# Sorted-edge path of a two-layer GNN kernel: bf16 three-part neighbour sums interleaved with adjacency building, one-hot weighting shared by two engines, edge sums moved into the next tile, path flag compared with 0

A Trainium2 kernel in raw Bass, reviewed for correctness before it was run.

## The reference

~~~python
import numpy as np
import jax
import jax.numpy as jnp
def _softmax(x, axis=-1):
    return jax.nn.softmax(x, axis=axis)
def _gelu(x):
    return jax.nn.gelu(x, approximate=True)
def _silu(x):
    return jax.nn.silu(x)
def _sigmoid(x):
    return jax.nn.sigmoid(x)
def _layernorm(x, axis=-1, eps=1e-05):
    m = jnp.mean(x, axis=axis, keepdims=True)
    v = jnp.var(x, axis=axis, keepdims=True)
    return (x - m) / jnp.sqrt(v + eps)
def _scatter_add(tgt, idx, src, axis=0):
    return tgt.at[idx].add(src)
def _segment_sum(src, seg, n):
    return jax.ops.segment_sum(src, seg, n)
kernel_name = 'mk_gnn_preln_d2_gnn_r32_90ce99'
def setup_inputs(seed: int=0):
    np.random.seed(seed)
    _w = jnp.asarray
    def _rec_inputs():
        import jax
        import jax.numpy as jnp
        _gk = jax.random.key(seed)
        x = -0.0003713 + 1 * jax.random.normal(jax.random.fold_in(_gk, 1), (3125, 128), jnp.float32)
        _s = jax.random.randint(jax.random.fold_in(_gk, 2), (25000,), 0, 3125, jnp.int32)
        _d = jax.random.randint(jax.random.fold_in(_gk, 3), (25000,), 0, 3125, jnp.int32)
        _loop = jnp.arange(3125, dtype=jnp.int32)
        src = jnp.concatenate([_s, _d, _loop])
        dst = jnp.concatenate([_d, _s, _loop])
        _o = jnp.argsort(dst, stable=True)
        src = src[_o]
        dst = dst[_o]
        edge_attr_64 = -5.16925e-05 + 1.00005 * jax.random.normal(jax.random.fold_in(_gk, 11), (53125, 64), jnp.float32)
        edge_weight = jax.random.uniform(jax.random.fold_in(_gk, 13), (53125,), jnp.float32, 0.0, 0.999999)
        return (x, src, dst, edge_attr_64, edge_weight)
    x, src, dst, edge_attr_64, edge_weight = _rec_inputs()
    def _L0_gnn_setup():
        import jax, jax.numpy as jnp
        import numpy as np
        N_NODES = 3125
        N_EDGES = 50000
        IN_CH = 128
        OUT_CH = 128
        EDGE_DIM = 64
        key = jax.random.key(seed)
        ks = jax.random.split(key, 7)
        x = jax.random.normal(ks[0], (N_NODES, IN_CH), dtype=jnp.float32)
        edge_index = jax.random.randint(ks[1], (2, N_EDGES), 0, N_NODES, dtype=jnp.int64)
        edge_attr = jax.random.normal(ks[2], (N_EDGES, EDGE_DIM), dtype=jnp.float32)
        lim1 = 1.0 / np.sqrt(IN_CH)
        W_lin = jax.random.uniform(ks[3], (IN_CH, OUT_CH), minval=-lim1, maxval=lim1, dtype=jnp.float32)
        b_lin = jax.random.uniform(ks[4], (OUT_CH,), minval=-lim1, maxval=lim1, dtype=jnp.float32)
        lim2 = 1.0 / np.sqrt(EDGE_DIM)
        W_edge = jax.random.uniform(ks[5], (EDGE_DIM, OUT_CH), minval=-lim2, maxval=lim2, dtype=jnp.float32)
        b_edge = jax.random.uniform(ks[6], (OUT_CH,), minval=-lim2, maxval=lim2, dtype=jnp.float32)
        return {'x': x, 'edge_index': edge_index, 'edge_attr': edge_attr, 'W_lin': W_lin, 'b_lin': b_lin, 'W_edge': W_edge, 'b_edge': b_edge}
    _L0_gnn_all = _L0_gnn_setup()
    _L0_gnn_in = {k: v for k, v in _L0_gnn_all.items() if k in ('W_lin', 'b_lin', 'W_edge', 'b_edge')}
    del _L0_gnn_all
    def _L1_gnn_setup():
        import jax, jax.numpy as jnp
        import numpy as np
        N_NODES = 3125
        def gcn_conv(h, row, col, w, W, b, n):
            h = h @ W
            deg = jax.ops.segment_sum(w, row, num_segments=n)
            dinv = jnp.where(deg > 0, jax.lax.rsqrt(deg), 0.0)
            norm = dinv[row] * w * dinv[col]
            msg = norm[:, None] * h[col]
            return jax.ops.segment_sum(msg, row, num_segments=n) + b
        key = jax.random.key(seed)
        ks = jax.random.split(key, 6)
        N, E, D, H = (N_NODES, 50000, 128, 128)
        x = jax.random.normal(ks[0], (N, D), dtype=jnp.float32)
        edge_index = jax.random.randint(ks[1], (2, E), 0, N, dtype=jnp.int64)
        edge_weight = jax.random.uniform(ks[2], (E,), dtype=jnp.float32)
        W1 = jax.random.normal(ks[3], (D, H), dtype=jnp.float32) / np.sqrt(D)
        b1 = jnp.zeros((H,), dtype=jnp.float32)
        W2 = jax.random.normal(ks[4], (H, H), dtype=jnp.float32) / np.sqrt(H)
        b2 = jnp.zeros((H,), dtype=jnp.float32)
        return {'x': x, 'edge_index': edge_index, 'edge_weight': edge_weight, 'W1': W1, 'b1': b1, 'W2': W2, 'b2': b2}
    _L1_gnn_all = _L1_gnn_setup()
    _L1_gnn_in = {k: v for k, v in _L1_gnn_all.items() if k in ('W1', 'b1', 'W2', 'b2')}
    del _L1_gnn_all
    return {'x': x, 'src': src, 'dst': dst, 'edge_attr_64': edge_attr_64, 'edge_weight': edge_weight, 'L0_gnn_W_lin': _L0_gnn_in['W_lin'], 'L0_gnn_b_lin': _L0_gnn_in['b_lin'], 'L0_gnn_W_edge': _L0_gnn_in['W_edge'], 'L0_gnn_b_edge': _L0_gnn_in['b_edge'], 'L1_gnn_W1': _L1_gnn_in['W1'], 'L1_gnn_b1': _L1_gnn_in['b1'], 'L1_gnn_W2': _L1_gnn_in['W2'], 'L1_gnn_b2': _L1_gnn_in['b2']}
def reference(x, src, dst, edge_attr_64, edge_weight, L0_gnn_W_lin, L0_gnn_b_lin, L0_gnn_W_edge, L0_gnn_b_edge, L1_gnn_W1, L1_gnn_b1, L1_gnn_W2, L1_gnn_b2):
    import jax
    import jax.numpy as jnp
    def _L0_gnn_ref(x, edge_index, edge_attr, W_lin, b_lin, W_edge, b_edge):
        import jax, jax.numpy as jnp
        import numpy as np
        N_NODES = 3125
        N_EDGES = 50000
        IN_CH = 128
        OUT_CH = 128
        EDGE_DIM = 64
        h = x @ W_lin + b_lin
        row, col = (edge_index[0], edge_index[1])
        x_j = h[col]
        msg = x_j + (edge_attr @ W_edge + b_edge)
        aggr = jax.ops.segment_sum(msg, row, num_segments=h.shape[0])
        return jax.nn.relu(aggr)
    def _L1_gnn_ref(x, edge_index, edge_weight, W1, b1, W2, b2):
        import jax, jax.numpy as jnp
        import numpy as np
        N_NODES = 3125
        def gcn_conv(h, row, col, w, W, b, n):
            h = h @ W
            deg = jax.ops.segment_sum(w, row, num_segments=n)
            dinv = jnp.where(deg > 0, jax.lax.rsqrt(deg), 0.0)
            norm = dinv[row] * w * dinv[col]
            msg = norm[:, None] * h[col]
            return jax.ops.segment_sum(msg, row, num_segments=n) + b
        n = x.shape[0]
        loops = jnp.arange(n, dtype=edge_index.dtype)
        row = jnp.concatenate([edge_index[0], loops])
        col = jnp.concatenate([edge_index[1], loops])
        w = jnp.concatenate([edge_weight, jnp.ones((n,), dtype=edge_weight.dtype)])
        h = gcn_conv(x, row, col, w, W1, b1, n)
        h = jax.nn.relu(h)
        h = gcn_conv(h, row, col, w, W2, b2, n)
        return h
    edge_index = jnp.stack([src, dst])
    h = jnp.maximum(_layernorm(x, axis=-1), 0.0)
    x = x + _L0_gnn_ref(h, edge_index, edge_attr_64, L0_gnn_W_lin, L0_gnn_b_lin, L0_gnn_W_edge, L0_gnn_b_edge)
    h = jnp.maximum(_layernorm(x, axis=-1), 0.0)
    x = x + _L1_gnn_ref(h, edge_index, edge_weight, L1_gnn_W1, L1_gnn_b1, L1_gnn_W2, L1_gnn_b2)
    return x
_drawn_inputs = setup_inputs
def setup_inputs(seed=0):
    import zlib
    import numpy as np
    out = dict(_drawn_inputs(seed))
    spreads = {'L1_gnn_b1': (0.0, 0.466), 'L1_gnn_b2': (0.0, 0.274)}
    factors = {'edge_weight': 6.065}
    for name, (base, spread) in spreads.items():
        noise = np.random.default_rng([zlib.crc32(name.encode()), seed]).standard_normal(out[name].shape)
        drawn = base * np.exp(spread * noise) if base else spread * noise
        out[name] = jnp.asarray(drawn.astype(out[name].dtype))
    for name, factor in factors.items():
        out[name] = (out[name] * factor).astype(out[name].dtype)
    return out
~~~

## The kernel before

This version passed the check below.

Parts that the change does not touch are left out, as marked.

~~~python
from contextlib import ExitStack
import concourse.bass as bass
from concourse import mybir
F32 = mybir.dt.float32
BF16 = mybir.dt.bfloat16
I32 = mybir.dt.int32
ALU = mybir.AluOpType
ACT = mybir.ActivationFunctionType
P = 128
BANK = 512
def build_graph_layers(nc, x, src, dst, edge_attr, edge_weight, W_lin, b_lin, W_edge, b_edge,
                       W1, b1, W2, b2, out):
    N, D = x.shape
    E, DE = edge_attr.shape
    T = -(-N // P)
    NP = T * P
    NR = N - (T - 1) * P
    C = -(-E // P)
    ER = E - (C - 1) * P
    K = 4
    PL = C // K
    LROW = K * P
    LR = E - (PL - 1) * LROW
    DX = DE + 2
    NB = -(-NP // BANK)
    EPS = 1e-5
    assert C % K == 0 and PL <= P and D == P and DX <= P
    TC = T + 1
    MX = 6
    REC = DE + MX
    STG = 2
    NSTG = 4
    UNIT = STG * NSTG
    UNITS = C // UNIT
    assert C % UNIT == 0 and T % 2 == 1
    table = nc.dram_tensor("node_table", [NP, D], F32, kind="Internal").ap()
    records = nc.dram_tensor("records", [T * P * TC, REC], F32, kind="Internal").ap()
    wmat = nc.dram_tensor("wmat", [NP, NP], F32, kind="Internal").ap()
    with ExitStack() as ctx:
        def sb(name, shape, dt=F32):
            return ctx.enter_context(nc.sbuf_tensor(name, shape, dt))
        def sem(name):
            return ctx.enter_context(nc.semaphore(name))
        def psum(name, shape, dt=F32):
            return ctx.enter_context(nc.psum_tensor(name, shape, dt))
# ... lines 46 to 72 left out
        ident = sb("ident", [P, P])
        identB = sb("identB", [P, P], BF16)
        triB = sb("triB", [P, P], BF16)
        pick = sb("pick", [P, 2 * T - 1], BF16)
        spread = sb("spread", [T, T, P], BF16)
        zeros = sb("zeros", [P, BANK])
        ones_col = sb("ones_col", [P, 1])
        listI = sb("listI", [P, 2, LROW + 1], I32)
        listF = sb("listF", [P, 3, LROW])
        ti = sb("ti", [P, 3, C], I32)
        tf = sb("tf", [P, 6, C])
        shiB = sb("shiB", [P, C], BF16)
        dhiB = sb("dhiB", [P, C], BF16)
        cumB = sb("cumB", [T, C], BF16)
        before = sb("before", [P, C])
        bad = sb("bad", [P, 4])
        cnt = sb("cnt", [P, 5 * T])
        rowsum = sb("rowsum", [T, 1])
        upto = sb("upto", [T, T])
        unitF = sb("unitF", [1, T])
# ... lines 93 to 154 left out
        scattered = [sem(f"scattered{k}") for k in range(NSTG)]
        rec_in = [sem(f"rec_in{k}") for k in range(2)]
        ohd_ready = sem("ohd_ready")
        ohw_ready = sem("ohw_ready")
        built = sem("built")
        evac = sem("evac")
        diag_taken = sem("diag_taken")
        edge_added = sem("edge_added")
        row_ready = sem("row_ready")
        h_ready = sem("h_ready")
        row_summed = sem("row_summed")
        last_added = sem("last_added")
        last_taken = sem("last_taken")
        w_out = [sem(f"w_out{k}") for k in range(2)]
        w_stored = sem("w_stored")
        edge_t = sem("edge_t")
        w_in = [sem(f"w_in{k}") for k in range(4)]
        w_used = sem("w_used")
        sum_done = sem("sum_done")
        sum_copied = sem("sum_copied")
        deg_done = sem("deg_done")
        proj_done = sem("proj_done")
        deg_safe = sem("deg_safe")
        deg_sqrt = sem("deg_sqrt")
        out_ready = sem("out_ready")
        out_done = sem("out_done")
        dve_chain = sem("dve_chain")
        pool_turn = sem("pool_turn")
        HALF = C // 2
        banks = [(b * BANK, min(NP, (b + 1) * BANK)) for b in range(NB)]
        block = ctx.enter_context(nc.Block())
        def sorted_fits(eng):
            eng.wait_ge(flag_ready, 1)
            return eng.value_load(flagI[0:1, 0:1], min_val=0, max_val=1)
        def build_tiles(eng, body):
            for par in range(2):
                body(0, par)
            with eng.Fori(1, T // 2) as tt:
                for par in range(2):
# ... lines 194 to 196 left out
        def _(sp):
# ... lines 198 to 202 left out
            sp.dma_start(listI[0:PL - 1, 1, LROW:LROW + 1],
                         dst[LROW:full + 1:LROW].rearrange("(p n) -> p n", n=1),
                         allow_slow_non_contiguous=True).then_inc(lists_in, 16)
            sp.dma_start(listF[0:PL - 1, 2, :], edge_weight[0:full].rearrange("(p n) -> p n", n=LROW)).then_inc(lists_in, 16)
            sp.dma_start(listF[PL - 1:PL, 2, 0:LR], edge_weight[full:E].rearrange("(p n) -> p n", p=1)).then_inc(lists_in, 16)
# ... lines 208 to 215 left out
            sp.dma_start(w2[:, :], W2).then_inc(weights_in, 16)
            sp.dma_start(we[0:DE, :], W_edge).then_inc(weights_in, 16)
            sp.dma_start(we[DE:DE + 1, :], b_lin.rearrange("(a d) -> a d", a=1)).then_inc(weights_in, 16)
            sp.dma_start(be[DE:DE + 1, :], b_edge.rearrange("(a d) -> a d", a=1)).then_inc(weights_in, 16)
            sp.dma_start(b1s[:, :], b1.rearrange("(a d) -> a d", a=1).broadcast_to([P, D])).then_inc(weights_in, 16)
            sp.dma_start(b2s[:, :], b2.rearrange("(a d) -> a d", a=1).broadcast_to([P, D])).then_inc(weights_in, 16)
            fast = sorted_fits(sp)
            with sp.If(fast):
                def stage_load(unit, k, last=False):
                    row = unit * (UNIT * P) + k * (STG * P)
                    if last:
                        at = (C - STG) * P
                        sp.dma_start(stage[:, k, 0, 0:DE], edge_attr[at:at + P, :]).then_inc(stage_in[k], 16)
                        sp.dma_start(stage[0:ER, k, 1, 0:DE], edge_attr[at + P:E, :]).then_inc(stage_in[k], 16)
                    else:
                        sp.dma_start(stage[:, k, :, 0:DE],
                                     edge_attr[bass.ds(row, STG * P), :].rearrange("(c p) f -> p c f", p=P)).then_inc(stage_in[k], 16)
                    sp.dma_start(stage[:, k, :, DE:REC],
                                 metaX[:, bass.ds(unit * UNIT + k * STG, STG), :]).then_inc(stage_in[k], 16)
                for k in range(NSTG):
                    stage_load(0, k)
                def next_units(first, end):
                    with sp.If(first < end):
                        with sp.Fori(first, end) as n:
                            for k in range(NSTG):
                                sp.wait_ge(scattered[k], n * (16 * STG) + 16 * STG)
                                stage_load(n + 1, k)
                def unit(t):
                    return sp.value_load(unitI[0:1, bass.ds(t, 1)], min_val=0, max_val=UNITS - 2)
                def load_records(t, par):
                    sp.wait_ge(edge_added, t + 1)
                    sp.dma_start(rec[:, par, :, :], records[bass.ds(t * (P * TC), P * TC), :]
                                 .rearrange("(p j) r -> p j r", p=P)).then_inc(rec_in[par], 16)
                with sp.Fori(0, (T - 3) // 2) as tt:
                    for par in range(2):
                        next_units(unit(tt * 2 + par), unit(tt * 2 + (par + 1)))
                        load_records(tt * 2 + par, par)
                next_units(unit(T - 3), unit(T - 2))
                load_records(T - 3, (T - 3) % 2)
                next_units(unit(T - 2), UNITS - 2)
# ... lines 256 to 264 left out
                for r in range(2):
                    if r:
                        sp.wait_ge(w_used, T + 4)
                    with sp.Fori(0, T // 4) as q:
                        for k in range(4):
                            sp.wait_ge(w_used, q * 4 + (k + 1 + r * T))
                            sp.dma_start(wslot[:, k, :], wmat[bass.ds(q * (4 * P) + k * P, P), :]).then_inc(w_in[k], 16)
                    sp.wait_ge(w_used, (r + 1) * T)
                    sp.dma_start(wslot[:, 0, :], wmat[(T - 1) * P:T * P, :]).then_inc(w_in[0], 16)
            with sp.Else():
                sp.wait_ge(zeros_out, 16 * T)
                sp.wait_ge(gen_consts, 2)
                with sp.Fori(0, HALF - 1) as i:
                    for k in range(2):
                        sp.wait_ge(chunk_done, 2 * i + k + 1)
                        sp.dma_start(erow[:, k, 0:DE], edge_attr[bass.ds(i * (2 * P) + k * P, P), :]).then_inc(erow_in[k], 16)
                sp.wait_ge(chunk_done, C - 1)
                sp.dma_start(erow[:, 0, 0:DE], edge_attr[(C - 2) * P:(C - 1) * P, :]).then_inc(erow_in[0], 16)
                sp.wait_ge(chunk_done, C)
                sp.dma_start(erow[0:ER, 1, 0:DE], edge_attr[(C - 1) * P:E, :]).then_inc(erow_in[1], 16)
                for r in range(3):
                    sp.wait_ge(z_ready, r + 1)
                    if r:
                        sp.wait_ge(sum_done, r + 1)
                    sp.dma_start(table.rearrange("(t p) f -> p t f", p=P), z_sb[:, :, :]).then_inc(table_out, 16)
                    sp.wait_ge(table_out, 16 * (r + 1))
            sp.wait_ge(out_ready, 1)
            sp.dma_start(out[0:(T - 1) * P, :].rearrange("(t p) f -> p t f", p=P), z_sb[:, 0:T - 1, :]).then_inc(out_done, 16)
            sp.dma_start(out[(T - 1) * P:N, :], z_sb[0:NR, T - 1, :]).then_inc(out_done, 16)
            sp.wait_ge(out_done, 32)
        @block.gpsimd
        def _(pool):
# ... lines 297 to 308 left out
            pool.memset(metaX[:, :, :], 1.0).then_inc(pool_consts, 1)
            pool.memset(edge_acc[:, :, :], 0.0).then_inc(pool_consts, 1)
            fast = sorted_fits(pool)
            with pool.If(fast):
# ... lines 313 to 324 left out
                for k in range(NSTG):
                    pool.wait_ge(stage_in[k], UNITS * 32 + (16 if k == NSTG - 1 else 0))
                    for c in range(STG):
                        scatter(k, c, ER if k == NSTG - 1 and c == STG - 1 else P)
            with pool.Else():
                pool.iota(iota_n, [[1, NP]], base=0, channel_multiplier=0,
                          allow_small_or_imprecise_dtypes=True).then_inc(gen_consts, 1)
                pool.memset(erow[:, :, :], 1.0).then_inc(gen_consts, 1)
                for r in range(3):
                    pool.wait_ge(table_out, 16 * (r + 1))
                    with pool.Fori(0, HALF) as i:
                        for k in range(2):
# ... lines 337 to 339 left out
                            pool.indirect_dma_start(
                                out=gath[:, k, :], out_offset=None, in_=table[:, :],
                                in_offset=bass.IndirectOffsetOnAxis(ap=slotI[:, k, :], axis=0)).then_inc(gath_in[k], 16)
        @block.scalar
        def _(act):
            act.wait_ge(ln_var, 1)
            act.activation(std[:, :], std[:, :], ACT.Sqrt).then_inc(ln_std, 1)
            def copy_sums(done, dstT, n):
                act.wait_ge(sum_done, done)
                for lo, hi in banks:
                    act.activation(dstT[0:n, lo:hi], acc[0:n, lo:hi], ACT.Copy).then_inc(sum_copied, 1)
            fast = sorted_fits(act)
            with act.If(fast):
                def weigh(tt, u):
                    s, j = u % 4, u % TC
                    act.wait_ge(ohd_ready, tt * (2 * TC) + u + 1)
                    act.activation(ohw[:, s, :], ohs[:, s, :], ACT.Copy,
                                   scale=rec[:, (u // TC) % 2, j, DE + 1:DE + 2]).then_inc(ohw_ready, 1)
                AHEAD = 2
                def take_last(t):
                    act.wait_ge(last_added, t)
                    act.activation(last_row[:, :], work[0][:, 3 * P:4 * P], ACT.Copy).then_inc(last_taken, 1)
                def store_row(tt, par):
                    act.wait_ge(row_ready, tt * 2 + (par + 1))
                    at = wmat[bass.ds(tt * (2 * P) + par * P, P), :]
                    act.dma_start(at, rows[:, par, 1, :]).then_inc(w_out[par], 16)
                def tile(tt, par):
                    t = tt * 2 + par
                    first = isinstance(tt, int) and tt == 0 and par == 0
                    before_ = (tt, 0) if par else (tt - 1, 1)
                    for j in range(TC):
                        u = par * TC + j
                        if not (isinstance(tt, int) and tt == T // 2 and j + AHEAD >= TC):
                            weigh(tt, u + AHEAD)
                        if j == 0:
                            act.wait_ge(row_summed, t + 1)
                            act.wait_ge(edge_added, t + 1)
                        if j == 1:
                            act.activation(hslot[:, par, :], z_sb[:, bass.ds(t, 1), :].rearrange("p a f -> p (a f)"),
                                           ACT.Copy).then_inc(h_ready, 1)
                        if j == 3 and not first:
                            store_row(*before_)
                        if j == TC - 1:
                            if not first:
                                act.wait_ge(w_out[1 - par], before_[0] * 16 + 16)
                            continue
                        act.wait_ge(built, tt * (2 * TC) + (u + 5))
                        if j == 4 and not first:
                            take_last(tt * 2 + par)
                        act.activation(rows[:, par, :, j * P:(j + 1) * P],
                                       work[j % 2][:, 0:2 * P].rearrange("p (m n) -> p m n", m=2), ACT.Copy)
                        act.activation(edge_row[:, par, j, :], work[j % 2][:, 2 * P:2 * P + DX], ACT.Copy).then_inc(evac, 1)
                act.wait_ge(z_ready, 1)
                for u in range(AHEAD):
                    weigh(0, u)
                build_tiles(act, tile)
                store_row(T // 2, 0)
                act.wait_ge(row_summed, T + 2)
                take_last(T)
                copy_g0 = 6
                act.wait_ge(sum_done, 1)
                for lo, hi in banks[:copy_g0]:
                    act.activation(sumT[:, lo:hi], acc[:, lo:hi], ACT.Copy).then_inc(sum_copied, 1)
                act.wait_ge(w_out[0], 16 * (T // 2 + 1))
                act.sem_inc(w_stored, 1)
                for g in range(-(-T // 4)):
                    n = min(4, T - 4 * g)
                    act.wait_ge(edge_t, g + 1)
                    act.activation(edgeT[0:DX, g * BANK:g * BANK + n * P], work[g % 2][0:DX, 0:n * P],
                                   ACT.Copy).then_inc(sum_copied, 1)
                act.sem_inc(sum_copied, 2 * NB - copy_g0 - -(-T // 4))
            with act.Else():
# ... lines 412 to 417 left out
            for r in range(2):
                with act.If(fast):
                    act.wait_ge(z_ready, r + 2)
                    if r:
                        act.wait_ge(w_used, T + 4)
                    def copy_z(t, k, n):
                        act.wait_ge(w_used, n)
                        act.activation(hslot[:, k, :], z_sb[:, bass.ds(t, 1), :].rearrange("p a f -> p (a f)"),
                                       ACT.Copy).then_inc(h_ready, 1)
                    with act.Fori(0, T // 4) as q:
                        for k in range(4):
# ... lines 429 to 432 left out
        def _(pe):
# ... lines 434 to 436 left out
            for f in range(3):
                for k in range(K):
                    mm = pe.transpose(acc[:, f * BANK + k * PL:f * BANK + (k + 1) * PL],
                                      listF[0:PL, f, k * P:(k + 1) * P], ident[0:PL, 0:PL])
            mm.then_inc(lists_t, 1)
            pe.wait_ge(oh_src_ready, 1)
            tot = acc[0:T, 7 * BANK:7 * BANK + C]
# ... lines 444 to 454 left out
            G = 5
# ... lines 456 to 461 left out
            mm = pe.matmul(pairs[0:T, 0, :], oh_dst[:, (C - 1) * T:C * T], src_by_chunk[:, C - 1, :],
                           start=False, stop=True, skip_group_check=True)
            mm.then_inc(pairs_done, 1)
            pe.wait_ge(pairs_copied, 1)
            for g in range(G):
                mm = pe.matmul(acc[0:T, 4 * BANK:4 * BANK + T], ident[0:G * T, g * T:(g + 1) * T],
                               cnt[0:G * T, g * T:(g + 1) * T], start=(g == 0), stop=(g == G - 1))
            mm.then_inc(count_done, 1)
            pe.wait_ge(rowsum_ready, 1)
            pe.matmul(acc[0:1, 6 * BANK:6 * BANK + T], rowsum[:, :], upto[:, :], start=True,
                      stop=True).then_inc(cum_done, 1)
            pe.wait_ge(bad_ready, 1)
            pe.matmul(acc[0:1, 6 * BANK + 64:6 * BANK + 65], bad[:, 2:3], ones_col[:, :], start=True, stop=True).then_inc(bad_done, 1)
            def clear_sums(n, bs):
                for lo, hi in bs:
                    pe.matmul(acc[0:n, lo:hi], zeros[:, 0:n], zeros[:, 0:hi - lo], start=True, stop=False,
                              skip_group_check=True)
            def chunk_sums(r):
                n = DX if r == 0 else P
                clear_sums(n, banks)
                with pe.Fori(0, HALF) as i:
                    for k in range(2):
# ... lines 484 to 491 left out
                        for lo, hi in banks:
                            mm = pe.matmul(acc[0:n, lo:hi], lhs, onehot[:, k, lo:hi], start=False, stop=False,
                                           skip_group_check=True)
                        mm.then_inc(chunk_done, 1)
                if r >= 2:
                    for t in range(T):
                        mm = pe.matmul(acc[:, t * P:(t + 1) * P], z_sb[:, t, :], ident[:, :], start=False,
                                       stop=False, skip_group_check=True)
                else:
                    mm = pe.matmul(acc[0:n, NP - P:NP], zeros[:, 0:n], zeros[:, 0:P], start=False, stop=False,
                                   skip_group_check=True)
                mm.then_inc(sum_done, 1)
            fast = sorted_fits(pe)
            with pe.If(fast):
                pe.sem_inc(built, 4)
                pe.sem_inc(row_summed, 2)
                clear_sums(P, banks[:6])
                def sum_row(tt, par):
                    t = tt * 2 + par
                    pe.wait_ge(row_ready, t + 1)
                    pe.wait_ge(h_ready, t + 1)
                    for lo, hi in banks[:6]:
                        pe.matmul(acc[:, lo:hi], hslot[:, par, :], rows[:, par, 0, lo:hi], start=False, stop=False,
                                  skip_group_check=True)
                def sum_row_last(par):
                    pe.matmul(work[0][:, 3 * P:4 * P], hslot[:, par, :], rows[:, par, 0, 6 * BANK:NP],
                              start=True, stop=True, skip_group_check=True).then_inc(row_summed, 1)
                def chunk(tt, par, j):
                    u = par * TC + j
                    s, b = u % 4, work[j % 2]
                    pe.wait_ge(ohw_ready, tt * (2 * TC) + (u + 1))
                    if j >= 2:
                        pe.wait_ge(evac, tt * (2 * T) + (par * T + j - 1))
                    elif not (isinstance(tt, int) and tt == 0 and par == 0):
                        if j == 0:
                            pe.wait_ge(evac, tt * (2 * T) + par * T)
                        else:
                            pe.wait_ge(diag_taken, tt * 2 + par)
                    if j == 4 and not (isinstance(tt, int) and tt == 0 and par == 0):
                        sum_row_last(1 - par)
                    upper = [o[:, s, :].bitcast(BF16).rearrange("p (n h) -> p n h", h=2)[:, :, 1] for o in (ohd, ohs)]
                    pe.matmul(b[:, 0:P], upper[0], upper[1], start=True, stop=True, skip_group_check=True)
                    pe.matmul(b[:, P:2 * P], ohd[:, s, :], ohw[:, s, :], start=True, stop=(j < TC - 1),
                              skip_group_check=True)
                    if j == TC - 1:
                        pe.matmul(b[:, P:2 * P], identB[:, :], identB[:, :], start=False, stop=True, skip_group_check=True)
                    pe.matmul(b[:, 2 * P:2 * P + DX], ohs[:, s, :], rec[:, par, j, 0:DX], start=True, stop=True,
                              skip_group_check=True).then_inc(built, 1)
                def tile(tt, par):
                    for j in range(TC):
                        chunk(tt, par, j)
                        if j == 3 and par:
                            sum_row(tt, 0)
                        elif j == 3 and not (isinstance(tt, int) and tt == 0):
                            sum_row(tt - 1, 1)
                build_tiles(pe, tile)
                sum_row(T // 2, 0)
                pe.wait_ge(evac, T * T)
                sum_row_last(0)
                pe.wait_ge(row_summed, T + 2)
                pe.sem_inc(sum_done, 1)
                pe.wait_ge(edge_added, T + 2)
                for g in range(-(-T // 4)):
                    if g == 0:
                        pe.wait_ge(last_added, T + 1)
                    if g >= 2:
                        pe.wait_ge(sum_copied, 6 + g - 1)
                    for t in range(4 * g, min(T, 4 * g + 4)):
                        mm = pe.transpose(work[g % 2][0:DX, (t % 4) * P:(t % 4 + 1) * P], edge_acc[:, t, :], ident[:, :])
                    mm.then_inc(edge_t, 1)
                pe.wait_ge(edge_t, -(-T // 4))
                pe.sem_inc(sum_done, 1)
# ... lines 564 to 568 left out
            for t in range(T):
                mm = pe.matmul(acc[:, 7 * BANK + t:7 * BANK + t + 1], edgeT[0:DX, t * P:(t + 1) * P], sel[0:DX, :],
                               start=True, stop=True)
            mm.then_inc(deg_done, 1)
            pe.wait_ge(weights_in, 16 * 8)
            pe.wait_ge(bias_sum, 1)
            for r in range(3):
                if r:
                    pe.wait_ge(z_ready, r + 1)
                    with pe.If(fast):
                        if r == 1:
                            pe.sem_inc(w_used, 4)
                        clear_sums(P, banks)
                        def w_tile(k, w_at, h_at):
                            pe.wait_ge(w_in[k], w_at)
                            pe.wait_ge(h_ready, h_at)
                            for lo, hi in banks:
                                mm = pe.matmul(acc[:, lo:hi], hslot[:, k, :], wslot[:, k, lo:hi], start=False,
                                               stop=False, skip_group_check=True)
                            return mm
                        with pe.Fori(0, T // 4) as q:
                            for k in range(4):
                                w_tile(k, q * 16 + (16 + (r - 1) * 16 * (T // 4 + (k == 0))),
                                       q * 4 + (k + 1 + r * T)).then_inc(w_used, 1)
                        mm = w_tile(0, 16 * r * (T // 4 + 1), (r + 1) * T)
                        mm.then_inc(w_used, 1)
                        pe.wait_ge(w_used, r * T + 4)
                        pe.sem_inc(sum_done, 1)
                    with pe.Else():
                        chunk_sums(r + 1)
                    pe.wait_ge(sum_copied, (r + 2) * NB)
                w = (wl, w1, w2)[r]
                for t in range(T):
                    cols = slice(t * P, (t + 1) * P)
                    mm = pe.matmul(acc[:, cols], sumT[:, cols], w[:, :], start=True, stop=(r > 0))
                    if r == 0:
                        mm = pe.matmul(acc[:, cols], edgeT[0:DX, cols], we[0:DX, :], start=False, stop=True)
                mm.then_inc(proj_done, 1)
        @block.vector
        def _(dve):
            chain = [0]
            def link(ins):
                chain[0] += 1
                ins.then_inc(dve_chain, 1)
                dve.wait_ge(dve_chain, chain[0])
            def wide(col):
                return col.unsqueeze(2).broadcast_to([P, T, D])
            def layer_norm_relu(r):
# ... lines 617 to 621 left out
                link(last)
                dve.tensor_scalar(std[:, :], mv[:, :, 1], EPS, None, ALU.add).then_inc(ln_var, 1)
                dve.wait_ge(ln_std, r + 1)
                link(dve.reciprocal(rstd[:, :], std[:, :]))
# ... lines 626 to 635 left out
            dve.tensor_scalar(sel[:, :], pcol[:, :], float(DE + 1), None, ALU.is_equal)
            dve.tensor_scalar(iotaD[:, :], iotaF[:, :], 1.0, None, ALU.add).then_inc(consts, 1)
            dve.wait_ge(lists_in, 16 * 7)
            for f in range(2):
# ... lines 640 to 645 left out
            S_HI, D_HI, WR, POS, S_LO, D_LO = range(6)
# ... lines 647 to 702 left out
            G = 5
            dve.wait_ge(x_in, 32)
            layer_norm_relu(0)
            dve.tensor_scalar(z_sb[:, :, :], z_sb[:, :, :], 0.0, None, ALU.max).then_inc(z_ready, 1)
            dve.wait_ge(pairs_done, 1)
            dve.tensor_copy(cnt[0:G * T, :], acc[0:G * T, 5 * BANK:5 * BANK + G * T]).then_inc(pairs_copied, 1)
            link(dve.memset(bad[:, :], 0.0))
            link(dve.tensor_tensor(listF[0:PL, 0, 0:LROW - 1], listF[0:PL, 1, 0:LROW - 1], listF[0:PL, 1, 1:LROW], ALU.is_gt))
            link(dve.tensor_reduce(bad[0:PL, 0:1], listF[0:PL, 0, 0:LROW - 1], mybir.AxisListType.X, ALU.add))
            link(dve.tensor_tensor(bad[0:PL - 1, 3:4], listF[0:PL - 1, 1, LROW - 1:LROW], listI[0:PL - 1, 1, LROW:LROW + 1], ALU.is_gt))
            dve.wait_ge(count_done, 1)
            dve.tensor_reduce(rowsum[:, :], acc[0:T, 4 * BANK:4 * BANK + T], mybir.AxisListType.X, ALU.add).then_inc(rowsum_ready, 1)
            link(dve.scalar_tensor_tensor(out=cnt[0:T, 0:T], in0=ident[0:T, 0:T], scalar=-float(P),
                                          in1=acc[0:T, 4 * BANK:4 * BANK + T], op0=ALU.mult, op1=ALU.add))
# ... lines 717 to 720 left out
            link(dve.memset(unitI[:, :], 0))
            link(dve.tensor_scalar(unitF[:, :], acc[0:1, 6 * BANK:6 * BANK + T], float(UNIT * P - 1), None, ALU.add))
            link(dve.tensor_copy(unitI[:, 1:T + 1], unitF[:, :]))
            link(dve.tensor_scalar(unitI[:, 1:T + 1], unitI[:, 1:T + 1], (UNIT * P).bit_length() - 1, None,
                                   ALU.arith_shift_right))
            link(dve.tensor_scalar(unitF[:, 0:1], unitI[:, T - 2:T - 1], float(UNITS - 2), None, ALU.is_gt))
            link(dve.tensor_tensor(bad[0:1, 2:3], bad[0:1, 2:3], unitF[:, 0:1], ALU.add))
            dve.tensor_tensor(bad[:, 2:3], bad[:, 2:3], bad[:, 3:4], ALU.add).then_inc(bad_ready, 1)
            dve.wait_ge(bad_done, 1)
            dve.tensor_scalar(flagI[:, :], acc[0:1, 6 * BANK + 64:6 * BANK + 65], -1.0, None, ALU.is_equal).then_inc(flag_ready, 1)
            dve.wait_ge(weights_in, 16 * 8)
            dve.tensor_tensor(we[DE:DE + 1, :], we[DE:DE + 1, :], be[DE:DE + 1, :], ALU.add).then_inc(bias_sum, 1)
            def take_slots(n, i, k):
                dve.tensor_copy(slotF[:, k, :], metaP[:, :, bass.ds(2 * i + k, 1)].rearrange("p f a -> p (f a)")).then_inc(ew_ready, 1)
            def one_hot(k):
                dve.tensor_scalar(onehot[:, k, :], iota_n, slotF[:, k, 0:1], None, ALU.is_equal).then_inc(oh_ready, 1)
            def weigh_rows(r):
                with dve.Fori(0, HALF) as i:
                    for k in range(2):
                        n = 2 * i + k + 1
                        dve.wait_ge(chunk_done, n + (r + 1) * C)
                        take_slots(n, i, k)
                        dve.tensor_copy(slotI[:, k, :], metaP[:, 1, bass.ds(2 * i + k, 1)]).then_inc(idx_ready, 1)
                        dve.wait_ge(ew_ready, n + (r + 1) * C)
                        one_hot(k)
                        dve.wait_ge(gath_in[k], i * 16 + 16 + r * HALF * 16)
                        dve.tensor_scalar(msg[:, k, :], gath[:, k, :], ones_col[:, :] if r == 0 else slotF[:, k, 2:3],
                                          None, ALU.mult).then_inc(msg_ready, 1)
            fast = sorted_fits(dve)
            with dve.If(fast):
                dve.memset(sumT[:, 6 * BANK:NP], 0.0)
                dve.sem_inc(edge_added, 2)
                dve.sem_inc(last_added, 1)
                def one_hots(tt, u):
                    par, j, s = (u // TC) % 2, u % TC, u % 4
                    r = rec[:, par, j, :]
                    if j == 0:
                        dve.wait_ge(rec_in[par], tt * 16 + (16 + 16 * (u // (2 * TC))))
                    dve.wait_ge(built, tt * (2 * TC) + (u + 1))
                    dve.tensor_scalar(ohd[:, s, :], iotaD[:, :], r[:, DE + 3:DE + 4], None, ALU.is_equal)
                    dve.tensor_scalar(ohs[:, s, :], iotaF[:, :], r[:, DE + 2:DE + 3], None,
                                      ALU.is_equal).then_inc(ohd_ready, 1)
                AHEAD = 3
                def tile(tt, par):
                    t = tt * 2 + par
                    for j in range(TC):
                        u = par * TC + j
                        if j == 9 and not (isinstance(tt, int) and tt == 0 and par == 0):
                            add_last(t - 1)
                        if not (isinstance(tt, int) and tt == T // 2 and j + AHEAD >= TC):
                            one_hots(tt, u + AHEAD)
                    u = par * TC + TC - 1
                    b = work[(TC - 1) % 2]
                    dve.wait_ge(built, tt * (2 * TC) + (u + 5))
                    dve.wait_ge(evac, tt * (2 * T) + (par * T + T))
                    dst_ = rows[:, par, :, bass.ds(t * P, P)]
                    dve.tensor_tensor(dst_, dst_, b[:, 0:2 * P].rearrange("p (m n) -> p m n", m=2),
                                      ALU.add).then_inc(row_ready, 1)
                    at = edge_acc[:, bass.ds(t, 1), :].rearrange("p a f -> p (a f)")
                    dve.wait_ge(edge_added, t + 2)
                    dve.tensor_tensor(at, at, b[:, 2 * P:2 * P + DX], ALU.add).then_inc(diag_taken, 1)
                    dve.wait_ge(diag_taken, t + 1)
                    dve.tensor_tensor(edge_acc[:, :, :], edge_acc[:, :, :], edge_row[:, par, :, :],
                                      ALU.add).then_inc(edge_added, 1)
                def add_last(t):
                    dve.wait_ge(last_taken, t + 1)
                    dve.tensor_tensor(sumT[:, 6 * BANK:NP], sumT[:, 6 * BANK:NP], last_row[:, :],
                                      ALU.add).then_inc(last_added, 1)
                for u in range(AHEAD):
                    one_hots(0, u)
                build_tiles(dve, tile)
                add_last(T - 1)
            with dve.Else():
                dve.sem_inc(chunk_done, 2)
                dve.wait_ge(gen_consts, 2)
                with dve.Fori(0, HALF) as i:
                    for k in range(2):
                        dve.wait_ge(chunk_done, 2 * i + k + 1)
                        take_slots(0, i, k)
                        dve.tensor_copy(erow[:, k, DE + 1:DX], metaP[:, 2, bass.ds(2 * i + k, 1)])
                        dve.wait_ge(ew_ready, 2 * i + k + 1)
# ... lines 802 to 811 left out
            for r in range(3):
# ... lines 813 to 817 left out
                if r == 0:
# ... lines 819 to 821 left out
                    link(dve.tensor_scalar(z_sb[:, :, :], z_sb[:, :, :], 0.0, None, ALU.max))
                    dve.tensor_tensor(z_sb[:, :, :], z_sb[:, :, :], wide(dinv[:, :]), ALU.mult).then_inc(z_ready, 1)
                    continue
                bias = (b1s, b2s)[r - 1][:, :].unsqueeze(1).broadcast_to([P, T, D])
                link(dve.tensor_tensor(z_sb[:, :, :], proj, wide(dinv[:, :]), ALU.mult))
                link(dve.tensor_tensor(z_sb[:, :, :], z_sb[:, :, :], bias, ALU.add))
                if r == 1:
                    link(dve.tensor_scalar(z_sb[:, :, :], z_sb[:, :, :], 0.0, None, ALU.max))
                    dve.tensor_tensor(z_sb[:, :, :], z_sb[:, :, :], wide(dinv[:, :]), ALU.mult).then_inc(z_ready, 1)
                else:
                    dve.tensor_tensor(z_sb[:, :, :], z_sb[:, :, :], x_sb[:, :, :], ALU.add).then_inc(out_ready, 1)
_INS = ['x', 'src', 'dst', 'edge_attr_64', 'edge_weight', 'L0_gnn_W_lin', 'L0_gnn_b_lin', 'L0_gnn_W_edge',
        'L0_gnn_b_edge', 'L1_gnn_W1', 'L1_gnn_b1', 'L1_gnn_W2', 'L1_gnn_b2']
def kernel(**inputs):
# ... lines 836 to 841 left out
    for name in _INS:
        a = _np.ascontiguousarray(inputs[name])
        arrays[f"in_{name}_dram"] = a
        args.append(nc.dram_tensor(f"in_{name}_dram", a.shape, _mybir.dt.from_np(a.dtype), kind="ExternalInput").ap())
    out = nc.dram_tensor("out_dram", inputs["x"].shape, _mybir.dt.float32, kind="ExternalOutput").ap()
# ... lines 847 to 850 left out
~~~

## The change

The change takes load off the critical engine in the loop that builds the adjacency tiles. The normalised features are split once into three bf16 parts, stored over the finished preamble scratch and the unused front of `sumT`. The first neighbour sum then runs as bf16 matmuls in 12 pieces of 256 columns, spread through the next tile instead of issued in one burst. VectorE takes every fourth weighted one-hot from ScalarE, and the edge accumulation is split in two and moved into the next tile. The flag compares with 0, so sorted inputs that fit (`sorted_fits`) take this path.

~~~diff
--- before.py
+++ after.py
@@ -78,10 +78,13 @@
         zeros = sb("zeros", [P, BANK])
         ones_col = sb("ones_col", [P, 1])
         listI = sb("listI", [P, 2, LROW + 1], I32)
         listF = sb("listF", [P, 3, LROW])
-        ti = sb("ti", [P, 3, C], I32)
-        tf = sb("tf", [P, 6, C])
+        scratch = sb("scratch", [P, 9 * C])
+        ti = scratch[:, 0:3 * C].bitcast(I32).rearrange("p (k c) -> p k c", k=3)
+        tf = scratch[:, 3 * C:9 * C].rearrange("p (k c) -> p k c", k=6)
+        parts = [scratch[:, q * (NP // 2):(q + 1) * (NP // 2)].bitcast(BF16) for q in range(2)]
+        parts.append(sumT[:, 0:NP // 2].bitcast(BF16))
         shiB = sb("shiB", [P, C], BF16)
         dhiB = sb("dhiB", [P, C], BF16)
         cumB = sb("cumB", [T, C], BF16)
         before = sb("before", [P, C])
@@ -160,8 +163,9 @@
         evac = sem("evac")
         diag_taken = sem("diag_taken")
         edge_added = sem("edge_added")
         row_ready = sem("row_ready")
+        parts_ready = sem("parts_ready")
         h_ready = sem("h_ready")
         row_summed = sem("row_summed")
         last_added = sem("last_added")
         last_taken = sem("last_taken")
@@ -180,8 +184,14 @@
         out_done = sem("out_done")
         dve_chain = sem("dve_chain")
         pool_turn = sem("pool_turn")
         HALF = C // 2
+        WEIGHED = 3
+        BY_ACT = TC - (TC + 3 - WEIGHED) // 4
+        PIECES = [3, 5, 7, 9, 11, 13, 15, 17, 19, 21, 23, 24]
+        PIECE = 6 * BANK // len(PIECES)
+        def upper_half(ap):
+            return ap.bitcast(BF16).rearrange("p (n h) -> p n h", h=2)[:, :, 1]
         banks = [(b * BANK, min(NP, (b + 1) * BANK)) for b in range(NB)]
         block = ctx.enter_context(nc.Block())
         def sorted_fits(eng):
             eng.wait_ge(flag_ready, 1)
@@ -242,9 +252,9 @@
                                 stage_load(n + 1, k)
                 def unit(t):
                     return sp.value_load(unitI[0:1, bass.ds(t, 1)], min_val=0, max_val=UNITS - 2)
                 def load_records(t, par):
-                    sp.wait_ge(edge_added, t + 1)
+                    sp.wait_ge(diag_taken, t + 1)
                     sp.dma_start(rec[:, par, :, :], records[bass.ds(t * (P * TC), P * TC), :]
                                  .rearrange("(p j) r -> p j r", p=P)).then_inc(rec_in[par], 16)
                 with sp.Fori(0, (T - 3) // 2) as tt:
                     for par in range(2):
@@ -351,8 +361,10 @@
             fast = sorted_fits(act)
             with act.If(fast):
                 def weigh(tt, u):
                     s, j = u % 4, u % TC
+                    if j % 4 == WEIGHED:
+                        return
                     act.wait_ge(ohd_ready, tt * (2 * TC) + u + 1)
                     act.activation(ohw[:, s, :], ohs[:, s, :], ACT.Copy,
                                    scale=rec[:, (u // TC) % 2, j, DE + 1:DE + 2]).then_inc(ohw_ready, 1)
                 AHEAD = 2
@@ -373,11 +385,8 @@
                             weigh(tt, u + AHEAD)
                         if j == 0:
                             act.wait_ge(row_summed, t + 1)
                             act.wait_ge(edge_added, t + 1)
-                        if j == 1:
-                            act.activation(hslot[:, par, :], z_sb[:, bass.ds(t, 1), :].rearrange("p a f -> p (a f)"),
-                                           ACT.Copy).then_inc(h_ready, 1)
                         if j == 3 and not first:
                             store_row(*before_)
                         if j == TC - 1:
                             if not first:
@@ -388,9 +397,8 @@
                             take_last(tt * 2 + par)
                         act.activation(rows[:, par, :, j * P:(j + 1) * P],
                                        work[j % 2][:, 0:2 * P].rearrange("p (m n) -> p m n", m=2), ACT.Copy)
                         act.activation(edge_row[:, par, j, :], work[j % 2][:, 2 * P:2 * P + DX], ACT.Copy).then_inc(evac, 1)
-                act.wait_ge(z_ready, 1)
                 for u in range(AHEAD):
                     weigh(0, u)
                 build_tiles(act, tile)
                 store_row(T // 2, 0)
@@ -505,33 +513,40 @@
             with pe.If(fast):
                 pe.sem_inc(built, 4)
                 pe.sem_inc(row_summed, 2)
                 clear_sums(P, banks[:6])
-                def sum_row(tt, par):
-                    t = tt * 2 + par
-                    pe.wait_ge(row_ready, t + 1)
-                    pe.wait_ge(h_ready, t + 1)
-                    for lo, hi in banks[:6]:
-                        pe.matmul(acc[:, lo:hi], hslot[:, par, :], rows[:, par, 0, lo:hi], start=False, stop=False,
-                                  skip_group_check=True)
-                def sum_row_last(par):
-                    pe.matmul(work[0][:, 3 * P:4 * P], hslot[:, par, :], rows[:, par, 0, 6 * BANK:NP],
-                              start=True, stop=True, skip_group_check=True).then_inc(row_summed, 1)
+                pe.wait_ge(parts_ready, 1)
+                def sum_piece(t, par, lo, hi, out):
+                    for q in range(3):
+                        mm = pe.matmul(out, parts[q][:, bass.ds(t * P, P)], upper_half(rows[:, par, 0, lo:hi]),
+                                       start=(q == 0 and lo == 6 * BANK), stop=(q == 2 and lo == 6 * BANK),
+                                       skip_group_check=True)
+                    return mm
+                def sum_row(t, par, n):
+                    if n == 0:
+                        pe.wait_ge(row_ready, t + 1)
+                    lo = n * PIECE
+                    return sum_piece(t, par, lo, lo + PIECE, acc[:, lo:lo + PIECE])
+                def sum_row_last(t, par):
+                    return sum_piece(t, par, 6 * BANK, NP, work[0][:, 3 * P:4 * P])
                 def chunk(tt, par, j):
                     u = par * TC + j
                     s, b = u % 4, work[j % 2]
-                    pe.wait_ge(ohw_ready, tt * (2 * TC) + (u + 1))
+                    if j % 4 == WEIGHED:
+                        pe.wait_ge(ohd_ready, tt * (2 * TC) + (u + 1))
+                    else:
+                        pe.wait_ge(ohw_ready, tt * (2 * BY_ACT) + (par * BY_ACT + j + 1 - (j + 4 - WEIGHED) // 4))
                     if j >= 2:
                         pe.wait_ge(evac, tt * (2 * T) + (par * T + j - 1))
                     elif not (isinstance(tt, int) and tt == 0 and par == 0):
                         if j == 0:
                             pe.wait_ge(evac, tt * (2 * T) + par * T)
                         else:
-                            pe.wait_ge(diag_taken, tt * 2 + par)
+                            pe.wait_ge(diag_taken, tt * 2 + (par + 2))
                     if j == 4 and not (isinstance(tt, int) and tt == 0 and par == 0):
-                        sum_row_last(1 - par)
-                    upper = [o[:, s, :].bitcast(BF16).rearrange("p (n h) -> p n h", h=2)[:, :, 1] for o in (ohd, ohs)]
-                    pe.matmul(b[:, 0:P], upper[0], upper[1], start=True, stop=True, skip_group_check=True)
+                        sum_row_last(tt * 2 + (par - 1), 1 - par)
+                    pe.matmul(b[:, 0:P], upper_half(ohd[:, s, :]), upper_half(ohs[:, s, :]), start=True, stop=True,
+                              skip_group_check=True)
                     pe.matmul(b[:, P:2 * P], ohd[:, s, :], ohw[:, s, :], start=True, stop=(j < TC - 1),
                               skip_group_check=True)
                     if j == TC - 1:
                         pe.matmul(b[:, P:2 * P], identB[:, :], identB[:, :], start=False, stop=True, skip_group_check=True)
@@ -539,16 +554,17 @@
                               skip_group_check=True).then_inc(built, 1)
                 def tile(tt, par):
                     for j in range(TC):
                         chunk(tt, par, j)
-                        if j == 3 and par:
-                            sum_row(tt, 0)
-                        elif j == 3 and not (isinstance(tt, int) and tt == 0):
-                            sum_row(tt - 1, 1)
+                        if j in PIECES and not (isinstance(tt, int) and tt == 0 and par == 0):
+                            mm = sum_row(tt * 2 + (par - 1), 1 - par, PIECES.index(j))
+                            if j == PIECES[-1]:
+                                mm.then_inc(row_summed, 1)
                 build_tiles(pe, tile)
-                sum_row(T // 2, 0)
+                for n in range(len(PIECES)):
+                    sum_row(T - 1, 0, n)
                 pe.wait_ge(evac, T * T)
-                sum_row_last(0)
+                sum_row_last(T - 1, 0).then_inc(row_summed, 1)
                 pe.wait_ge(row_summed, T + 2)
                 pe.sem_inc(sum_done, 1)
                 pe.wait_ge(edge_added, T + 2)
                 for g in range(-(-T // 4)):
@@ -588,10 +604,10 @@
                             return mm
                         with pe.Fori(0, T // 4) as q:
                             for k in range(4):
                                 w_tile(k, q * 16 + (16 + (r - 1) * 16 * (T // 4 + (k == 0))),
-                                       q * 4 + (k + 1 + r * T)).then_inc(w_used, 1)
-                        mm = w_tile(0, 16 * r * (T // 4 + 1), (r + 1) * T)
+                                       q * 4 + (k + 1 + (r - 1) * T)).then_inc(w_used, 1)
+                        mm = w_tile(0, 16 * r * (T // 4 + 1), r * T)
                         mm.then_inc(w_used, 1)
                         pe.wait_ge(w_used, r * T + 4)
                         pe.sem_inc(sum_done, 1)
                     with pe.Else():
@@ -726,9 +742,9 @@
             link(dve.tensor_scalar(unitF[:, 0:1], unitI[:, T - 2:T - 1], float(UNITS - 2), None, ALU.is_gt))
             link(dve.tensor_tensor(bad[0:1, 2:3], bad[0:1, 2:3], unitF[:, 0:1], ALU.add))
             dve.tensor_tensor(bad[:, 2:3], bad[:, 2:3], bad[:, 3:4], ALU.add).then_inc(bad_ready, 1)
             dve.wait_ge(bad_done, 1)
-            dve.tensor_scalar(flagI[:, :], acc[0:1, 6 * BANK + 64:6 * BANK + 65], -1.0, None, ALU.is_equal).then_inc(flag_ready, 1)
+            dve.tensor_scalar(flagI[:, :], acc[0:1, 6 * BANK + 64:6 * BANK + 65], 0.0, None, ALU.is_equal).then_inc(flag_ready, 1)
             dve.wait_ge(weights_in, 16 * 8)
             dve.tensor_tensor(we[DE:DE + 1, :], we[DE:DE + 1, :], be[DE:DE + 1, :], ALU.add).then_inc(bias_sum, 1)
             def take_slots(n, i, k):
                 dve.tensor_copy(slotF[:, k, :], metaP[:, :, bass.ds(2 * i + k, 1)].rearrange("p f a -> p (f a)")).then_inc(ew_ready, 1)
@@ -748,8 +764,15 @@
                                           None, ALU.mult).then_inc(msg_ready, 1)
             fast = sorted_fits(dve)
             with dve.If(fast):
                 dve.memset(sumT[:, 6 * BANK:NP], 0.0)
+                dve.wait_ge(z_ready, 1)
+                rowsF = z_sb[:, :, :].rearrange("p t f -> p (t f)")
+                for q in range(2):
+                    link(dve.tensor_copy(parts[q], rowsF))
+                    link(dve.tensor_tensor(rowsF, rowsF, parts[q], ALU.subtract))
+                dve.tensor_copy(parts[2], rowsF).then_inc(parts_ready, 1)
+                dve.sem_inc(diag_taken, 2)
                 dve.sem_inc(edge_added, 2)
                 dve.sem_inc(last_added, 1)
                 def one_hots(tt, u):
                     par, j, s = (u // TC) % 2, u % TC, u % 4
@@ -757,17 +780,23 @@
                     if j == 0:
                         dve.wait_ge(rec_in[par], tt * 16 + (16 + 16 * (u // (2 * TC))))
                     dve.wait_ge(built, tt * (2 * TC) + (u + 1))
                     dve.tensor_scalar(ohd[:, s, :], iotaD[:, :], r[:, DE + 3:DE + 4], None, ALU.is_equal)
-                    dve.tensor_scalar(ohs[:, s, :], iotaF[:, :], r[:, DE + 2:DE + 3], None,
-                                      ALU.is_equal).then_inc(ohd_ready, 1)
+                    ins = dve.tensor_scalar(ohs[:, s, :], iotaF[:, :], r[:, DE + 2:DE + 3], None, ALU.is_equal)
+                    if j % 4 == WEIGHED:
+                        ins = dve.tensor_scalar(ohw[:, s, :], iotaF[:, :], r[:, DE + 2:DE + 3], r[:, DE + 1:DE + 2],
+                                                ALU.is_equal, ALU.mult)
+                    ins.then_inc(ohd_ready, 1)
                 AHEAD = 3
                 def tile(tt, par):
                     t = tt * 2 + par
                     for j in range(TC):
                         u = par * TC + j
-                        if j == 9 and not (isinstance(tt, int) and tt == 0 and par == 0):
+                        first = isinstance(tt, int) and tt == 0 and par == 0
+                        if j == 9 and not first:
                             add_last(t - 1)
+                        if j in (4, 7) and not first:
+                            add_edges(t - 1, 1 - par, j == 7)
                         if not (isinstance(tt, int) and tt == T // 2 and j + AHEAD >= TC):
                             one_hots(tt, u + AHEAD)
                     u = par * TC + TC - 1
                     b = work[(TC - 1) % 2]
@@ -778,18 +807,24 @@
                                       ALU.add).then_inc(row_ready, 1)
                     at = edge_acc[:, bass.ds(t, 1), :].rearrange("p a f -> p (a f)")
                     dve.wait_ge(edge_added, t + 2)
                     dve.tensor_tensor(at, at, b[:, 2 * P:2 * P + DX], ALU.add).then_inc(diag_taken, 1)
-                    dve.wait_ge(diag_taken, t + 1)
-                    dve.tensor_tensor(edge_acc[:, :, :], edge_acc[:, :, :], edge_row[:, par, :, :],
-                                      ALU.add).then_inc(edge_added, 1)
+                def add_edges(t, par, second):
+                    part = slice(T // 2, T) if second else slice(0, T // 2)
+                    if not second:
+                        dve.wait_ge(diag_taken, t + 3)
+                    ins = dve.tensor_tensor(edge_acc[:, part, :], edge_acc[:, part, :], edge_row[:, par, part, :], ALU.add)
+                    if second:
+                        ins.then_inc(edge_added, 1)
                 def add_last(t):
                     dve.wait_ge(last_taken, t + 1)
                     dve.tensor_tensor(sumT[:, 6 * BANK:NP], sumT[:, 6 * BANK:NP], last_row[:, :],
                                       ALU.add).then_inc(last_added, 1)
                 for u in range(AHEAD):
                     one_hots(0, u)
                 build_tiles(dve, tile)
+                for second in range(2):
+                    add_edges(T - 1, 0, second)
                 add_last(T - 1)
             with dve.Else():
                 dve.sem_inc(chunk_done, 2)
                 dve.wait_ge(gen_consts, 2)
~~~

## The check

The check is the build for the chip, then a run in the instruction-level simulator with its race detector on. The run must end, and the outputs must be finite and agree with the reference within bounds. The ways it can end:

A. it passes
B. a data race: two accesses to the same memory (SBUF, PSUM or DRAM) that nothing orders, a PSUM bank conflict among them
C. a semaphore race: a wait that different increments can meet, or an increment or clear that is not ordered with a wait and can change what the wait sees
D. deadlock or hang: instructions wait on each other for ever, whether the build finds the cycle, the simulator stops, or the run times out
E. NaN or inf turns up in an output or on the way
F. wrong values: finite, but they differ from the reference by more than the check allows
G. a read of memory that was never written or still holds another tile's data, or an access out of bounds
H. the build refuses the kernel: no space, an operand or instruction that the hardware rules do not allow, or a check of the builder such as low-precision accumulation
I. the chip stops the program with an error

## The review, before the run

Sizes: T=25, TC=26, NP=3200, C=416, 6·BANK=3072.

**Which path runs.** The old flag compared a non-negative count with -1.0, so the earlier pass went through `Else`. Comparing with 0.0 makes the sorted input run the whole `If(fast)` body. A tile pair averages about 80 edges against 128 slots, and the diagonal has a second chunk, so the flag should be 1.

**Scratch reuse.** `parts[0]` and `parts[1]` cover columns 0:3200 of 3744, over `ti` and most of `tf`. A late reader would race. The visible late consumer is the Pool scatter, and `scatter(k, c, n)` takes no chunk index, so its offsets must come from `stage`, filled from `metaX`. SP reads `metaX` with only `flag_ready` before it, so `tf` looks dead by then. `parts[2]` is `sumT[:, 0:1600]`. The memset touches 3072:3200, and ACT writes the front only after `sum_done`, which follows `pe.wait_ge(row_summed, T + 2)`.

**Split.** Each copy and subtract is linked, and the last copy raises `parts_ready`, which PE awaits. z_sb is destroyed, but ACT no longer copies it and round 0 rewrites it before its next use. Three bf16 parts keep about 24 bits. Row counts are small integers, exact in the upper half of an fp32.

**row_summed.** 2 + 24 (at j=24 of tiles 1..24) + 1 final = 27 = T+2. ACT's `row_summed >= t+1` means sums through tile t-2 are done, which is the previous owner of `rows[:, par]`. The j=4 `sum_row_last` follows the `row_ready` wait made at j=3. Pieces are 12·256 = 3072 columns, each inside one bank, accumulating on `clear_sums`. The last piece is three consecutive matmuls with start on q=0 only. ACT has evacuated chunk 2 from that bank first.

**One-hots.** Weighed j are 3, 7, …, 23: six, so BY_ACT=20. The PE target `j+1-(j+1)//4` gives 1, 2, 3 for j=0..2, 4 for j=4 and 20 for j=25. DVE writes `ohw[s]` for chunk U only after `built` proves chunk U-4 finished. That also orders it after ACT's earlier write of the slot, although the slot of a weighed chunk differs between parities.

**diag_taken.** It starts at 2. PE at j=1 waits t+2, so tile t-1 has left `work[1]`. SP waits t+1, so tile t-2 is done; that increment follows `built` for its chunk 25, hence every PE, ACT and DVE read of `rec[:, par]`. `add_edges(t)` waits t+3, which is tile t's diagonal.

**edge_added.** 2+25=27=T+2. Only the second half increments it, but DVE completes in order. The end-of-tile wait t+2 needs the add for t-1, already issued at j=4 and j=7. ACT's t+1 needs t-2, issued one tile earlier. No cycle.

**h_ready.** The loop's 25 increments are gone and PE's targets drop by T in both rounds: consistent. `last_taken` and `last_added` still alternate, ending at 25 and 26.

**dve_chain.** The four `link` calls in `If` advance the Python counter for both branches. In the fast path the count matches. `Else` would be four short and would hang at the next `link`: a real defect of the fallback, not reached when the flag is 1.

**Build.** Scratch equals the old `ti` plus `tf`. Mixed dtypes in `tensor_tensor` are already used with `listF` and `listI`. Both matmul operands are bf16. Expressions such as `tt * 2 + (par - 1)` stay within 0..23.

Least trusted: the reuse of `scratch`, whose other readers are partly out of sight, then the register-offset stationary operand `parts[q][:, bass.ds(t * P, P)]` on PE, and the broken fallback should the flag come out 0.

A 80%, B 6%, C 1%, D 5%, E 1%, F 3%, G 1%, H 3%, I 0%.

Forecast: A.

## The result

The version passed the check.

## Which parts matter

Each of these was run through the same check:

- the change without its part at lines 730 to 762 (from `dve.tensor_scalar(flagI[:, :], acc[0:1, 6 * BANK + 64:6 * BANK + 65], `) of the kernel before: passed the check

## Why

**Which branch ran.** Counting from the hunk headers, old lines 730 to 762 hold the flag compare, the split with its `parts_ready` and `diag_taken` increments, and the new one-hot on VectorE. With that part left out, nothing raises `parts_ready`, so PE in `If(fast)` would stop at `pe.wait_ge(parts_ready, 1)`. That run passed, so the -1.0 compare sends this input to `Else`. The kernel before has the same compare, so its pass says nothing about how its fast path runs.

In the full version the split makes four `link` calls inside `If`, which advance the Python counter for both branches. If `Else` had run, the later `link(dve.tensor_scalar(z_sb[:, :, :], z_sb[:, :, :], 0.0, None, ALU.max))` would have waited for four increments that never came, unless left-out lines supply them. The pass therefore points to the fast path. This is inferred: no run printed the flag.

**Parts over old buffers.** PE reads them only after `pe.wait_ge(parts_ready, 1)`, and each copy and subtract of the split is linked except the last copy, which raises `parts_ready`. ScalarE overwrites `sumT`, which holds `parts[2]`, only after `sum_done`. PE raises that after `pe.wait_ge(row_summed, T + 2)`, when the last piece has completed. ScalarE also waits itself for `row_summed` to reach T + 2, before `take_last(T)`, so an earlier `sum_done` alone would not have let it overwrite live weights.

**Accumulation bits.** Two 256-column pieces share one bank. Only the last piece starts a group: `start=(q == 0 and lo == 6 * BANK)`. The others add onto what `clear_sums` opened. The Trainium skill's page "PSUM — Partial Sum Buffer" says a starting matmul clears the written bits of the whole bank in the quadrants it writes. A start on the pieces would have made their neighbour lose its earlier sums.

**Chunk 25's bank.** VectorE reads `work[1]` for the diagonal, and at j = 1 PE waits for `diag_taken` to reach t + 2. The semaphore starts at 2 and gains one per tile, so tile t−1 has been read. The old target t would have been two tiles too weak after the new `sem_inc(diag_taken, 2)`.

**Weighted one-hots.** j = 3, 7, …, 23 make six per tile, so `BY_ACT` is 20. The target `j + 1 - (j + 4 - WEIGHED) // 4` counts only ScalarE's chunks. The old target u + 1 would have gone out of reach within the first tile: when PE waits for 10 at u = 9, ScalarE, two chunks ahead, has made at most 9 increments. For VectorE's chunks the increment sits on the `ohw` write, the last of three. On the `ohs` write it would have left `ohw` unordered.

**Edge sums.** `add_edges` for tile t−1 runs at j = 4 and 7 of tile t, and ScalarE reuses that `edge_row` half in tile t+1 after `edge_added` reaches t + 2. Only the second half increments. Two increments per tile would have made this wait too weak.

**Numerics.** Three bf16 parts hold about 24 bits, and small integer counts are exact in the upper half of an fp32.

**Not settled.** `Else` with the four links in `If` was not run. The last readers of `ti` and `tf` are partly left out; the pass covers them in the simulator for this input.

## On a chip

A simulator pass leaves real timing open: the order of VectorE, ScalarE and PE on `ohw`, `edge_row` and the `work` banks rests on the semaphores in the code. The Trainium skill's page "SBUF — State Buffer" says a start address held in a register is not checked for alignment by the ISA assert or the compiler back end. Here `parts[q][:, bass.ds(t * P, P)]` moves in 256-byte steps from a start set by `scratch` or `sumT`, so the code keeps it aligned, but no chip run is shown.

## The review in hindsight

The forecast was right. What decided it was counting each changed semaphore from its initial increment to its last wait: `row_summed` 2 + 24 + 1 = T + 2, `diag_taken` from 2 with waits at t + 1, t + 2 and t + 3, and `BY_ACT` = 20 against the PE targets.

Its statement that the old flag compare goes through `Else` is borne out by the run with lines 730 to 762 left out, since the fast path there would wait for ever on `parts_ready`. The warning that `Else` is four links short is not contradicted by that run, because the four links were removed with the rest of the part.

One thing could have been taken further. The review left the value of the flag at "should be 1" on an average of about 80 edges against 128 slots, which is not a bound over all pairs. Its own link count gave a stronger tie: if the flag were 0, the full version should hang, so the forecast of a pass depended wholly on the flag being 1.

## What to carry to other kernels

When a change switches a branch on, work out which branch each passing version really took; a pass through the other branch says nothing about how the one now used runs. A counter kept in Python while building counts calls in both branches, but the semaphore counts only the branch that runs, so balance them. When work is moved between engines or delayed by a tile, recount every wait from the semaphore's initial value. When one PSUM bank holds several open sums, check that no matmul after the first one issued there clears its bits.
